# A change to a kernel

A Trainium2 kernel in raw Bass. Each change is traced through the code before it is run; then its result is given, and at the end why.

## The inputs

From the reference program:

~~~python
kernel_name = 'mk_early_fusion_d1_tok_img768_r4_0cab35'
~~~

The reference program's inputs, by name, type and shape:

~~~text
x: float32 [4, 3, 96, 96]
txt: float32 [4, 512, 192]
L0_tok_W: float32 [192, 768]
L0_tok_b: float32 [192]
L0_tok_class_token: float32 [1, 192]
L0_tok_pos_embedding: float32 [37, 192]
L0_attn_w_qkv: float32 [192, 576]
L0_attn_b_qkv: float32 [576]
L0_attn_w_out: float32 [192, 192]
L0_attn_b_out: float32 [192]
L0_attn_w_mem: float32 [192, 192]
L0_attn_b_mem: float32 [192]
L0_attn_memory: float32 [1, 64, 192]
L0_ffn_router_w: float32 [8, 192]
L0_ffn_w1: float32 [8, 192, 768]
L0_ffn_w2: float32 [8, 768, 192]
~~~

## The kernel

This version passes the check below. Parts that the changes do not touch are left out, as marked.

~~~python
from contextlib import ExitStack
import concourse.bass as bass
from concourse import mybir
from concourse.alu_op_type import AluOpType as ALU
F32 = mybir.dt.float32
BF16 = mybir.dt.bfloat16
U32 = mybir.dt.uint32
I32 = mybir.dt.int32
F32R = mybir.dt.float32r
ACT = mybir.ActivationFunctionType
AX = mybir.AxisListType.X
P = 128
B = 4
D = 192
DL = D - P
H, HD = 12, 16
NPATCH = 36
NIMG = NPATCH + 1
NTXT = 512
T = NIMG + NTXT
TT = 5
NT = B * TT
PD = 768
PC = PD // P
MEM = 64
GH = 4
G = H // GH
KQ = 6 * HD
KM = KQ + 4
KEYS = 5 * P
SIDE = 64
MROW = 32
QC = 183
NC = T // QC
VW = 32
NE, DFF, TOPK = 8, 768, 2
FC = DFF // P
SLOT_TILES = (B * T * TOPK + NE * (P - 1)) // P
EXP_TILES = (B * T + P - 1) // P
EPS = 1e-5
NROWS = B * T + P
XW = D + 2
EXP_ROWS = (EXP_TILES + 1) * P
EMPTY_TILE = NE * EXP_ROWS // P
FIRST_TILES = 18
AHEAD = 2
assert FIRST_TILES * P < 2 * (B - 1) * T - NE * (P - 1) + P
SW = 1536
Q_PARTS, K_PARTS = (0, 0, 0, 1, 1, 2), (0, 1, 2, 0, 1, 0)
QKC = 2 * D // P
CHUNKS_OF = ((0, 2), (2, 3))
R = 3
C_ID, C_TRI, C_ONE = 0, P, 2 * P
C_PREF = 3 * P
C_TAU = C_PREF + NE
C_K = C_TAU + SLOT_TILES
C_VALID = C_K + EXP_TILES
C_SEL = C_VALID + NT
C_ROW = C_SEL + NIMG
C_BASE = C_ROW + NT
C_FIRST = C_BASE + NE
C_PAD = C_FIRST + NE
C_N = C_PAD + XW
def rows_of(t):
    return P if t < TT - 1 else NIMG
def weight_chunks():
    cuts = lambda n: [(c, min(SW, n - c)) for c in range(0, n, SW)]
    up = [(w, c, n) for w in ("w1a", "w1b") for c, n in cuts(NE * DFF)]
    edges = [0, 8, 15, 21, 27, 34, 41, NE * FC]
    return up + [("w2", x * D, (y - x) * D) for x, y in zip(edges, edges[1:])]
CHUNKS = weight_chunks()
UP_CHUNKS = sum(w != "w2" for w, _, _ in CHUNKS)
EARLY = UP_CHUNKS + 3
LEAD = 8
PHASE = 0.42
ROOT_STEPS, TOP2_STEPS, SLOT_STEPS, TABLE_STEPS = 4, 4, 3, 4
ROOT_GUESS = 0x5F3759DF
WORK = {"xT": 0.3, "qk": 1.3, "v": 0.7, "split": 0.75, "stack": 0.5, "max": 0.8, "norm": 0.8, "attT": 0.3, "proj": 1.4,
        "ln2": 0.3, "ln2T": 0.3, "router": 0.4, "top2": 0.8, "chances": 0.3, "rank": 1.0, "slot": 0.8, "tiles": 0.8, "scatter": 0.1,
        "root": 0.6, "whi": 2.0, "wload": 0.5}
def plan():
    front = lambda b: [("ln1", b * TT), ("ln1", b * TT + 1), ("xT", b * TT)] + [s for t in range(TT + 1) for s in (
        ([("ln1", b * TT + t + 2)] if t + 2 < TT else []) +
        ([("xT", b * TT + t + 1)] if t + 1 < TT else []) +
        ([("qk", b * TT + t), ("v", b * TT + t)] + [("split", b * TT + t, x) for x in range(2)] if t < TT else []) +
        ([("stack", b * TT + t - 1, x) for x in range(2)] if 1 <= t else []))] + [("swap", b)]
    maxima = lambda g: [("max", g, t, j) for t in range(TT) for j in range(GH + 1 if t < TT - 1 else 3)] + [("negmax", g)]
    merge = lambda b: [s for t in range(TT + 4) for s in (
        ([("proj", b * TT + t - 4)] if 4 <= t else []) +
        ([("attT", b * TT + t - 2)] if 2 <= t < TT + 2 else []) +
        ([("norm", b * TT + t, l) for l in range(2)] if t < TT else []))]
    tiles = lambda which: [("tiles", which, x) for x in range(TABLE_STEPS)]
    gate = lambda b: [("root", b, x) for x in range(ROOT_STEPS)] + [s for t in range(TT + 4) for s in (
        ([("router", b * TT + t - 4)] if 4 <= t else []) +
        ([("ln2T", b * TT + t - 2)] if 2 <= t < TT + 2 else []) +
# ... lines 96 to 100 left out
    def spread(stages, start, end):
        cost = [WORK.get(s[0], 0.1) for s in stages]
        done = 0.0
        for s, c in zip(stages, cost):
            fill.append((start + (end - start) * (done + c / 2) / sum(cost), len(fill), s))
            done += c
# ... lines 107 to 116 left out
    last = (NG - G) * units
# ... lines 118 to 179 left out
    done = rounds + choose + rank
# ... lines 181 to 183 left out
            scatters = scatters[1:]
        if i >= FIRST_TILES - 6 and i < FIRST_TILES - 2:
            order += [("pad", x) for x in range(2 * (i - FIRST_TILES + 6), 2 * (i - FIRST_TILES + 7))]
        order += [("xload", i + 2), ("xT2", i + 2)] + (pieces[2 * i] if 2 * i < len(pieces) else [])
        order += [("down", i), ("total", i)] + (pieces[2 * i + 1] if 2 * i + 1 < len(pieces) else [])
        order += [("hid", i + 1), ("high", i + 1), ("low", i + 1), ("result", i), ("acc", i), ("up", i + 2), ("gelu", i + 2)]
    assert not scatters and 2 * FIRST_TILES >= len(pieces)
    return order
ORDER = plan()
JOBS = {"img": "D", "mem": "AA", "memT": "AA", "xT": "A", "qk": "A", "v": "A", "stack": "A", "max": "D",
        "maxT": "A", "norm": "D", "attT": "A", "proj": "D", "ln2T": "A", "router": "D", "rank": "D"}
def in_merge(s):
    return s[0] in ("norm", "attT", "proj") and s[1] >= NT - TT + AHEAD
def in_gate(s):
    return (s[0] in ("ln2T", "router") and s[1] >= NT - TT) or s == ("rank", B - 1)
MERGE_BANKS, GATE_BANKS = 4, 2
def ring_plan():
    place, drain, bank, after, last, count, nth = {}, {}, {}, {}, {}, {"A": 0, "D": 0}, [0, 0, 0]
    for s in [("mem",), ("img", 0), ("memT",)] + ORDER:
        for part, who in enumerate(JOBS.get(s[0], "")):
            key, which = s + (part,), 1 if in_merge(s) else 2 if in_gate(s) else 0
            count[who] += 1
            place[key] = len(place)
            drain[key] = (who, count[who])
            bank[key] = (nth[0] % R, R + nth[1] % MERGE_BANKS, R + nth[2] % GATE_BANKS)[which]
            nth[which] += 1
            after[key] = last.get(bank[key])
            last[bank[key]] = key
    return place, drain, bank, after, last
PLACE, DRAIN, BANK, AFTER, LAST = ring_plan()
def build(nc, a, out):
    ctx = ExitStack()
    sb = lambda name, shape, dt=F32: ctx.enter_context(nc.sbuf_tensor(name, shape, dt))
    sem = lambda name: ctx.enter_context(nc.semaphore(name))
    with ctx:
# ... lines 219 to 221 left out
        top = lambda name, shape, dt=F32: nc.sbuf_tensor(name, shape, dt, side="right")
# ... lines 223 to 237 left out
        oT_odd = ctx.enter_context(top("oT_odd", [P, G, 2, T]))
        rec = ctx.enter_context(top("rec", [P, 2, G, GH]))
        prod = ctx.enter_context(top("prod", [P, 2, G, GH, HD]))
        att = ctx.enter_context(top("att", [P, 2, D]))
        wout = [sb("wout_a", [P, D]), sb("wout_b", [DL + 1, D])]
        wr = [sb("wr_a", [P, NE]), sb("wr_b", [DL, NE])]
        stats = sb("stats", [P, NT, 6])
        mv = sb("mv", [P, NT, 2])
        ve = sb("ve", [P, NT])
        rn = sb("rn", [P, NT])
        rstd = sb("rstd", [P, NT])
        xT = [sb("xT_a", [P, 2, P]), sb("xT_b", [DL + 1, 2, P])]
        logit = sb("logit", [P, NT, NE])
        both = sb("both", [P, TT + 1, NE])
        sofar = sb("sofar", [P, NE])
        slot = sb("slot", [P, B, 2, TT], U32)
        taken = sb("taken", [P, NE])
        origin = sb("origin", [P, NE + 1])
        pad = sb("pad", [P, NE], I32)
        tex = sb("tex", [P, SLOT_TILES], I32)
        tile_of = sb("tile_of", [P, SLOT_TILES], I32)
        tag = sb("tag", [P, SLOT_TILES * 2])
        with ExitStack() as early:
            esb = lambda name, shape, dt=F32: early.enter_context(nc.sbuf_tensor(name, shape, dt))
            patchT = esb("patchT", [P, PC, B, NIMG])
            tokw = esb("tokw", [P, PC, D])
            clsb = esb("clsb", [2, D])
            pos = esb("pos", [NIMG, D])
            wmem = [esb("wmem_a", [P, D]), esb("wmem_b", [DL + 1, D])]
            memT = [esb("memT_a", [P, MEM]), esb("memT_b", [DL + 1, MEM])]
            koff = esb("koff", [KM - KQ, KEYS])
            koffb = esb("koffb", [KM - KQ, KEYS], BF16)
            wqkv = [esb("wqkv_a", [P, 3 * D]), esb("wqkv_b", [DL + 1, 3 * D])]
            qst, kst, val = [[], []], [[], []], [None, None]
            val[0] = esb("val0", [P, 6, H, VW])
            for j in range(G):
                qst[0].append(esb(f"qst0_{j}", [P, GH, T], BF16))
                kst[0].append(esb(f"kst0_{j}", [P, GH, KEYS], BF16))
            qk = esb("qk", [P, 2, 2 * D])
            qkp = esb("qk_parts", [P, 2, 3, 2 * D], BF16)
            rest = esb("rest", [P, 2 * D])
            partsT = esb("partsT", [P, QKC, 3, KEYS], BF16)
            oT_even = esb("oT_even", [P, G, 2, T])
            for j in range(G):
                qst[1].append(esb(f"qst1_{j}", [P, GH, T], BF16))
                kst[1].append(esb(f"kst1_{j}", [P, GH, KEYS], BF16))
            val[1] = esb("val1", [P, 6, H, VW])
            mx = esb("mx", [P, 2, TT, GH])
            mt = esb("mt", [P, 2, TT, GH, 2])
            mp = esb("mp", [P, 2, TT, GH, 4], BF16)
            mrow = esb("mrow", [MROW + 8, T], BF16)
            pr = esb("pr", [P, 3, 2, 2 * QC])
            stage = esb("stage", [P, 2, SW])
        oT = [oT_even, oT_odd]
        oh = sb("oh", [P, 2, TT, NE])
        w8 = sb("w8", [P, TT, NE])
        w8b = sb("w8b", [P, TT, NE])
        posn = sb("posn", [P, TT, NE])
        place = sb("place", [P, 2, TT, NE])
        m12 = sb("m12", [P, 2, TT])
        dd = sb("dd", [P, TT])
        gsum = sb("gsum", [P, TT])
        gw = sb("gw", [P, 2, TT])
        slotf = sb("slotf", [P, 2, TT])
        here = sb("here", [P, NE])
        count = sb("count", [P, NE])
# ... lines 304 to 312 left out
        with nc.sbuf_tensor("w1a_raw", [P, NE * DFF], F32) as w1a_raw:
# ... lines 314 to 317 left out
        with nc.sbuf_tensor("w2_raw", [P, NE * FC, 2, D], F32) as w2_raw:
            pass
        w2 = sb("w2", [P, NE * FC, 2, D], F32R)
        psS = ctx.enter_context(nc.psum_tensor("psS", [P, 2, 2, 512], F32))
        psO = ctx.enter_context(nc.psum_tensor("psO", [P, 512], F32))
        rings = ctx.enter_context(nc.psum_tensor("rings", [P, R, 512], F32))
        ring = [rings[:, i, :] for i in range(R)]
        swap = nc.dram_tensor("parts_transposed", (B, 2 * D, 3, KEYS), BF16, kind="Internal").ap()
        slots = nc.dram_tensor("slots", (NE * EXP_ROWS + P, XW), F32, kind="Internal").ap()
        ld_cst, ld_img, ld_first, ld_txt, ld_qkv, ld_mem, ld_out = (sem(n) for n in (
            "ld_cst", "ld_img", "ld_first_txt", "ld_txt", "ld_qkv", "ld_mem", "ld_out"))
        ld_w = [sem(f"ld_weights{k}") for k in range(len(CHUNKS))]
        s_whi, s_wlo, s_wlo_late = sem("s_weights_high"), sem("s_weights_low"), sem("s_late_weights_low")
        s_hst_last = sem("s_last_residual_stored")
        s_hst, s_padst = sem("s_residual_stored"), sem("s_empty_rows_stored")
        s_ring = sem("s_ring")
        s_dr = {"A": sem("s_drain_act"), "D": sem("s_drain_dve")}
        s_chain = sem("s_chain")
        s_const = sem("s_const")
        s_xn = sem("s_xn")
        s_split = sem("s_split")
        s_memsplit = sem("s_memsplit")
        s_koff, s_koffst = sem("s_koff"), sem("s_koff_placed")
        s_swap = sem("s_swap_stored")
        s_load = [sem(f"s_stacked_group{j}") for j in range(G)]
        s_neg = sem("s_neg")
# ... lines 344 to 355 left out
        s_half = sem("s_y_half")
        s_xh = sem("s_slot_xT_high")
        s_x = [sem("s_slot_x_even"), sem("s_slot_x_odd")]
        s_mx, s_mxT = sem("s_slot_xT_ps"), sem("s_slot_xT")
        s_h, s_g, s_hTp = sem("s_hidden"), sem("s_gelu"), sem("s_hiddenT_ps")
        s_hThi, s_hT = sem("s_hiddenT_high"), sem("s_hiddenT")
        s_y, s_ysum, s_ysb = sem("s_y"), sem("s_y_sum"), sem("s_y_sbuf")
        s_acc = sem("s_accumulated")
        W = DFF // 2
        N_CONST = 17
        banks = ring + [psS[:, buf, half, :] for buf in (1, 0) for half in range(2)]
        def bank(key):
            return banks[BANK[key]]
        def drain_of(eng, key):
            who, n = DRAIN[key]
            eng.wait_ge(s_dr[who], n)
        def job_free(eng, key):
            if AFTER[key] is not None:
                drain_of(eng, AFTER[key])
            elif BANK[key] >= R:
                eng.wait_ge(s_exp, B * G * NC * TT)
        def job_done(eng, key):
            eng.wait_ge(s_ring, PLACE[key] + 1)
        def drained(eng, key):
            drain_of(eng, key)
        def spare(b):
            return b - 1 if b else 2
        def second(b, t):
            return xw[:, spare(b) * TT + t, :]
        def group_rows(j):
            return slice(j * GH, (j + 1) * GH)
        def low_part(eng, k, half):
            w, c, n = CHUNKS[k]
            if w == "w2":
                x0, x1 = ((0, n // D // 2), (n // D // 2, n // D))[half]
                blocks = slice(c // D + x0, c // D + x1)
                return eng.tensor_tensor(w2[:, blocks, 1, :], w2_raw[:, blocks, 1, :], w2[:, blocks, 0, :], ALU.subtract)
            n //= 2
            c += half * n
            if w == "w1a":
                return eng.tensor_tensor(w1a[1][:, c:c + n], w1a_raw[:, c:c + n], w1a[0][:, c:c + n], ALU.subtract)
            return eng.tensor_tensor(w1b[DL:P, c:c + n], stage[DL:P, k % 2, half * n:(half + 1) * n], w1b[DL:P, c:c + n], ALU.subtract)
        block = ctx.enter_context(nc.Block())
        @block.sync
        def _(sp):
            sp.dma_start(cst[:], a["cst"]).then_inc(ld_cst, 16)
            def load(dst, src, done):
                sp.dma_start(dst[0][:], a[src][0:P, :]).then_inc(done, 16)
                sp.dma_start(dst[1][:], a[src][P:P + dst[1].shape[0], :]).then_inc(done, 16)
            def load_text(b, done):
                sp.dma_start(h_all[:, b * TT:b * TT + TT - 1, :],
                             a["txt"][b].rearrange("(t p) d -> p t d", p=P)).then_inc(done, 16)
            sp.dma_start(koff[:], a["koff"]).then_inc(ld_mem, 16)
            load(memT, "memT", ld_mem)
            load(wmem, "wmem", ld_mem)
# ... lines 411 to 420 left out
            def row_load(i):
# ... lines 422 to 435 left out
                sp.dma_start(tag[:, 2 * i:2 * i + 2], rows_x[:, D:XW]).then_inc(s_x[i % 2], 16)
            sp.wait_ge(s_koff, 1)
            for sl in range(2):
                for j in range(G):
                    sp.dma_start(kst[sl][j][KQ:KM, :, :],
                                 koffb[:].rearrange("p (o k) -> p o k", o=1).to_broadcast([KM - KQ, GH, KEYS])).then_inc(s_koffst, 16)
            for s in ORDER:
                if s[0] == "swap":
# ... lines 444 to 470 left out
                elif s[0] == "pad":
                    e = s[1]
                    sp.wait_ge(s_pad, 1)
                    first = sp.value_load(pad[0:1, e:e + 1], min_val=0, max_val=NE * EXP_ROWS - P)
                    sp.dma_start(slots[bass.ds(first, P), :], empty).then_inc(s_padst, 16)
                elif s[0] == "xload":
                    row_load(s[1])
                elif s[0] == "wload":
# ... lines 479 to 494 left out
                    if w == "w1b":
                        for half in range(2):
                            sp.dma_start(stage[half * DL:(half + 1) * DL, k % 2, 0:n],
                                         a["w1"][P:D, c:c + n]).then_inc(done, 16)
                    elif w == "w1a":
                        sp.dma_start(w1a_raw[:, c:c + n], a["w1"][0:P, c:c + n]).then_inc(done, 16)
                    else:
                        sp.dma_start(w2_raw[:, c // D:(c + n) // D, 1, :],
                                     a["w2"][:, c:c + n].rearrange("p (x d) -> p x d", d=D)).then_inc(done, 16)
            for i in range(FIRST_TILES + 2, SLOT_TILES):
                row_load(i)
        @block.gpsimd
        def _(pool):
            fills = [f for v in val for f in (
                (v[:], 0.0), (v[:, 0:TT - 1, :, HD:HD + 1], 1.0),
                (v[0:NIMG, TT - 1:TT, :, HD:HD + 1], 1.0), (v[MEM:P, TT:TT + 1, :, HD:HD + 1], 1.0))] + [
                     (xT[1][DL:DL + 1, :, :], 1.0), (qk[0:MEM, 0, 0:D], 0.0), (mv[:], 1.0), (mx[:], 0.0),
                     (mt[:], 0.0), (logit[:], 0.0), (both[:], 0.0), (sofar[:], 0.0), (origin[:], 4.0 * EMPTY_TILE)]
            for k, (dst, v) in enumerate(fills):
                pool.memset(dst, v).then_inc(s_const, 1)
                pool.wait_ge(s_const, k + 1)
            def accumulate(i):
                if i == 0:
                    pool.wait_ge(s_hst, 16 * ((B - 1) * TT + 1))
                elif i == FIRST_TILES:
                    pool.wait_ge(s_hst_last, 16 * TT)
                pool.wait_ge(s_ysb, i + 1)
                if i >= 1:
                    pool.wait_ge(s_acc, 16 * i)
                pool.indirect_dma_start(
                    out=out, out_offset=bass.IndirectOffsetOnAxis(ap=tag[:, 2 * i:2 * i + 1].bitcast(U32), axis=0),
                    in_=yb[:, i % 2, :], in_offset=None, compute_op=ALU.add).then_inc(s_acc, 16)
            for s in ORDER:
                if s[0] == "scatter":
                    b, t = s[1:]
                    n = rows_of(t)
                    if t == 0:
                        pool.wait_ge(s_slot, b + 1)
                        pool.wait_ge(s_x2, TT * (b + 1))
                    for c, src in ((0, xw[0:n, b * TT + t, :]), (1, second(b, t)[0:n])):
                        pool.indirect_dma_start(
                            out=slots, out_offset=bass.IndirectOffsetOnAxis(ap=slot[0:n, b, c, t:t + 1], axis=0),
                            in_=src, in_offset=None).then_inc(s_scat if b < B - 1 else s_scat_last, 16)
                elif s[0] == "acc":
                    accumulate(s[1])
            for i in range(FIRST_TILES, SLOT_TILES):
                accumulate(i)
            pool.wait_ge(s_acc, 16 * SLOT_TILES)
        @block.scalar
        def _(act):
            def transposed(dst, key, buf, n):
                job_done(act, key)
                act.activation(dst[0][:, buf, 0:n], bank(key)[:, 0:n], ACT.Copy)
                act.activation(dst[1][0:DL, buf, 0:n], bank(key)[0:DL, P:P + n], ACT.Copy).then_inc(s_dr["A"], 1)
            def hidden_steps(act):
                def gelu(i):
                    act.wait_ge(s_h, i + 1)
                    if isinstance(i, int) and i == 0:
                        act.wait_ge(s_hst, 16 * ((B - 1) * TT + 1))
                    act.activation(hg[:].rearrange("p (a f) -> p a f", a=2), psS[:, 0, :, 0:W], ACT.Gelu_apprx_tanh).then_inc(s_g, 1)
                def high(i):
                    act.wait_ge(s_hTp, i + 1)
                    for half in range(2):
                        act.activation(hTh[:, half * W:(half + 1) * W], ring[1 + half][:, 0:W], ACT.Copy).then_inc(s_hThi, 1)
                def result(i, cur):
                    act.wait_ge(s_ysum, i + 1)
                    act.wait_ge(s_acc, 16 * i - 16) if not isinstance(i, int) or i >= 2 else None
                    act.activation(yb[:, cur, :], ysum[:], ACT.Copy, scale=tag[:, bass.ds(2 * i + 1, 1)]).then_inc(s_ysb, 1)
                return gelu, high, result
            act.dma_start(tokw[:], a["tokw"]).then_inc(ld_img, 16)
            act.dma_start(patchT[:], a["patchT"]).then_inc(ld_img, 16)
            act.dma_start(clsb[:], a["clsb"]).then_inc(ld_img, 16)
            act.dma_start(pos[:], a["pos"]).then_inc(ld_img, 16)
            act.wait_ge(s_const, N_CONST)
            job_done(act, ("mem", 0))
            act.activation(qk[0:MEM, 0, D:2 * D], bank(("mem", 0))[0:MEM, 0:D], ACT.Copy).then_inc(s_dr["A"], 1)
            job_done(act, ("mem", 1))
            for sl in range(2):
                ins = act.activation(val[sl][MEM:P, TT, :, 0:HD],
                                     bank(("mem", 1))[MEM:P, 0:D].rearrange("p (h d) -> p h d", h=H), ACT.Copy)
            ins.then_inc(s_dr["A"], 1)
            act.activation(koffb[:], koff[:], ACT.Copy).then_inc(s_koff, 1)
            def transposed_parts(key, x, n, col):
                c0, c1 = CHUNKS_OF[x]
                job_done(act, key)
                src = bank(key)[:].bitcast(BF16)[:, 0:(c1 - c0) * 3 * P].rearrange("p (x t) -> p x t", t=P)
                dst = partsT[:, c0:c1].rearrange("p c s t -> p (c s) t")
                ins = act.activation(dst[:, :, col:col + n], src[:, :, 0:n], ACT.Copy)
                if n == NIMG:
                    ins = act.activation(dst[:, :, T:KEYS - MEM], src[:, :, 0:KEYS - MEM - T], ACT.Copy)
                ins.then_inc(s_dr["A"], 1)
            for x in range(2):
                transposed_parts(("memT", x), x, MEM, KEYS - MEM)
            gelu_of, high_of, result_of = hidden_steps(act)
            for s in ORDER:
                kind = s[0]
                if kind in ("xT", "attT", "ln2T"):
                    i = s[1]
                    n = rows_of(i % TT)
                    transposed(xT, s + (0,), i % 2, n)
                    if kind == "ln2T":
                        if i >= TT:
                            act.wait_ge(s_scat, 16 * 2 * TT * (i // TT))
                        act.activation(second(i // TT, i % TT)[0:n, 0:D], xn[0:n, i, :], ACT.Copy).then_inc(s_x2, 1)
                elif kind == "qk":
                    i = s[1]
                    n = rows_of(i % TT)
                    job_done(act, s + (0,))
                    if i >= 2:
                        act.wait_ge(s_split, 2 * (i - 2) + 1)
                    else:
                        act.wait_ge(s_memsplit, 1)
                    act.activation(qk[0:n, i % 2, :], bank(s + (0,))[0:n, 0:2 * D], ACT.Copy).then_inc(s_dr["A"], 1)
                elif kind == "v":
                    b, t = divmod(s[1], TT)
# ... lines 610 to 613 left out
                    act.activation(val[b % 2][0:n, t, :, 0:HD],
                                   bank(s + (0,))[0:n, 0:D].rearrange("p (h d) -> p h d", h=H), ACT.Copy).then_inc(s_dr["A"], 1)
                elif kind == "stack":
                    b, t = divmod(s[1], TT)
# ... lines 618 to 620 left out
                elif kind == "maxT":
# ... lines 622 to 625 left out
                    for r in (0, MROW):
                        ins = act.activation(mrow[r:r + 8, :], bank(s + (0,))[:].bitcast(BF16)[r:r + 8, 0:T], ACT.Copy)
                    ins.then_inc(s_dr["A"], 1)
                    drained(act, s + (0,))
                    act.sem_inc(s_mrow, 1)
# ... lines 631 to 636 left out
                elif kind == "keep":
# ... lines 638 to 643 left out
                    act.activation(oT[b % 2][:, g % G, :, q * QC:(q + 1) * QC],
                                   psO[:, 0:2 * QC].rearrange("p (l q) -> p l q", l=2), ACT.Copy).then_inc(s_keep, 1)
                elif kind == "chances":
                    act.wait_ge(s_shift, 2 * s[1] + 2)
# ... lines 648 to 677 left out
        def _(pe):
            def group(dst, pairs, **kw):
                for n, (l, r) in enumerate(pairs):
                    ins = pe.matmul(dst, l, r, start=(n == 0), stop=(n == len(pairs) - 1), **kw)
                return ins
            def transpose2(dst, src, n):
                pe.transpose(dst[:, 0:n], src[:, 0:P], ident[0:n, 0:n])
                return pe.transpose(dst[0:DL, P:P + n], src[:, P:D], ident[0:n, 0:n])
            def load_expert(i):
                return pe.value_load(tex[0:1, bass.ds(i, 1)], min_val=0, max_val=NE - 1)
            def slot_T(i, cur, pair):
                if isinstance(i, int) and i == 0:
                    drain_of(pe, LAST[0])
                pe.wait_ge(s_mxT, i) if not isinstance(i, int) or i >= 1 else None
                pe.wait_ge(s_x[cur], 48 * (pair + 1))
                pe.transpose(ring[0][:, 0:P], mx_in[:, cur, 0:P], ident)
                pe.transpose(ring[0][:, P:2 * P], mx_in[:, cur, P:2 * P], ident).then_inc(s_mx, 1)
# ... lines 695 to 707 left out
            def hidden_T(i):
                if isinstance(i, int) and i == 0:
                    drain_of(pe, LAST[1])
                    drain_of(pe, LAST[2])
                pe.wait_ge(s_g, i + 1)
                for c in range(FC):
                    ins = pe.transpose(ring[1 + c // 3][:, (c % 3) * P:(c % 3 + 1) * P], hg[:, c * P:(c + 1) * P], ident)
                ins.then_inc(s_hTp, 1)
# ... lines 716 to 731 left out
            def image(b):
                key = ("img", b, 0)
                job_free(pe, key)
                group(bank(key)[0:NIMG, 0:D], [(cst[0:2, C_SEL:C_SEL + NIMG], clsb[:])] +
                      [(patchT[:, k, b, :], tokw[:, k, :]) for k in range(PC)]).then_inc(s_ring, 1)
            pe.wait_ge(ld_mem, 80)
            for c, rows in enumerate((slice(0, MEM), slice(MEM, P))):
                key = ("mem", c)
                job_free(pe, key)
                group(bank(key)[rows, 0:D], [(memT[k][:], wmem[k][:]) for k in range(2)]).then_inc(s_ring, 1)
            pe.wait_ge(ld_img, 64)
            image(0)
            pe.wait_ge(s_memsplit, 1)
            def transpose_parts(key, x, buf, n):
                c0, c1 = CHUNKS_OF[x]
                job_free(pe, key)
                for c in range(c0, c1):
                    for part in range(3):
                        at_col = ((c - c0) * 3 + part) * P
                        ins = pe.transpose(bank(key)[:].bitcast(BF16)[:, at_col:at_col + n],
                                           qkp[0:n, buf, part, c * P:(c + 1) * P], identb[0:n, 0:n])
                ins.then_inc(s_ring, 1)
            for x in range(2):
                transpose_parts(("memT", x), x, 0, MEM)
            pe.wait_ge(ld_qkv, 32)
            pe.wait_ge(ld_out, 64)
            for s in ORDER:
                kind = s[0]
                if JOBS.get(kind):
                    i = s[1]
                    b, t = divmod(i, TT)
                    n = rows_of(t)
                if kind == "img":
                    image(s[1])
                elif kind == "xT2":
# ... lines 767 to 774 left out
                    hidden_T(s[1])
                elif kind == "down":
                    down(s[1], load_expert(s[1]))
                elif kind == "xT":
                    pe.wait_ge(s_xn, i + 1)
                    job_free(pe, s + (0,))
                    transpose2(bank(s + (0,)), xn[0:n, i, :], n).then_inc(s_ring, 1)
                elif kind in ("qk", "v"):
                    drained(pe, ("xT", i, 0))
                    lhs = (xT[0][:, i % 2, 0:n], xT[1][:, i % 2, 0:n])
                    c0, c1 = (0, 2 * D) if kind == "qk" else (2 * D, 3 * D)
                    job_free(pe, s + (0,))
                    group(bank(s + (0,))[0:n, 0:c1 - c0],
                          [(lhs[k], wqkv[k][:, c0:c1]) for k in range(2)]).then_inc(s_ring, 1)
                elif kind == "stack":
                    pe.wait_ge(s_split, 2 * i + 2)
                    transpose_parts(s + (0,), s[2], i % 2, n)
                elif kind == "max":
                    _, g, t, j = s
                    n, sl = rows_of(t), g // G % 2
                    if t == 0 and j == 0:
                        pe.wait_ge(s_load[g % G], 16 * 2 * 6 * (g // G + 1))
                    job_free(pe, s + (0,))
# ... lines 798 to 805 left out
                    for x, r, c, k0, k1 in products:
                        ins = pe.matmul(bank(s + (0,))[r:r + n, c:c + k1 - k0], qst[sl][g % G][0:KQ, x, t * P:t * P + n],
                                        kst[sl][g % G][0:KQ, x, k0:k1], start=True, stop=True)
                    ins.then_inc(s_ring, 1)
                elif kind == "maxT":
                    g = s[1]
                    pe.wait_ge(s_neg, g + 1)
                    job_free(pe, s + (0,))
                    for t in range(TT):
                        n = rows_of(t)
                        for half in range(2):
                            r, j = (0, 2 * half) if t < TT - 1 else (SIDE * half, 0)
                            ins = pe.transpose(bank(s + (0,))[:].bitcast(BF16)[MROW * half:MROW * half + 8, t * P:t * P + n],
                                               mp[r:r + n, g % 2, t, j:j + 2].rearrange("p j c -> p (j c)"),
                                               identb[r:r + n, r:r + n])
                    ins.then_inc(s_ring, 1)
                elif kind == "score":
                    n = s[1]
# ... lines 824 to 857 left out
                elif kind == "norm":
# ... lines 859 to 862 left out
                    for g in range(G):
                        ins = pe.transpose(bank(s + (0,))[0:n, g * P:(g + 1) * P],
                                           oT[b % 2][:, g, l, t * P:t * P + n], ident)
                    ins.then_inc(s_ring, 1)
                elif kind == "attT":
                    pe.wait_ge(s_att, i + 1)
                    job_free(pe, s + (0,))
                    transpose2(bank(s + (0,)), att[0:n, i % 2, :], n).then_inc(s_ring, 1)
                elif kind == "proj":
                    drained(pe, ("attT", i, 0))
                    job_free(pe, s + (0,))
                    group(bank(s + (0,))[0:n, 0:D], [(xT[k][:, i % 2, 0:n], wout[k][:]) for k in range(2)]).then_inc(s_ring, 1)
                elif kind == "ln2T":
                    pe.wait_ge(s_ln2, i + 1)
                    job_free(pe, s + (0,))
                    transpose2(bank(s + (0,)), xn[0:n, i, :], n).then_inc(s_ring, 1)
                elif kind == "router":
                    drained(pe, ("ln2T", i, 0))
                    job_free(pe, s + (0,))
                    group(bank(s + (0,))[0:n, 0:NE],
                          [(xT[0][:, i % 2, 0:n], wr[0][:]), (xT[1][0:DL, i % 2, 0:n], wr[1][:])]).then_inc(s_ring, 1)
                elif kind == "rank":
                    b = s[1]
# ... lines 886 to 892 left out
                    for t in range(TT):
                        ins = pe.matmul(bank(s + (0,))[:, (t + 1) * NE:width], ones,
                                        both[:, t:t + 1, :].to_broadcast([P, TT - t, NE]), start=False, stop=(t == TT - 1))
                    ins.then_inc(s_ring, 1)
            with pe.Fori(FIRST_TILES // 2, SLOT_TILES // 2 - 1) as pair:
                for u in range(2):
# ... lines 899 to 908 left out
        def _(dve):
            steps = [0]
            def link(ins):
                steps[0] += 1
                ins.then_inc(s_chain, 1)
                dve.wait_ge(s_chain, steps[0])
            def root(n0, n1, step):
                v, r, t = ve[:, n0:n1], rstd[:, n0:n1], rn[:, n0:n1]
                if step == 0:
                    dve.wait_ge(s_chain, steps[0])
                    link(dve.tensor_scalar(v, mv[:, n0:n1, 1], EPS, None, ALU.add))
                    link(dve.tensor_scalar(t.bitcast(I32), v.bitcast(I32), 1, None, ALU.logical_shift_right))
                    link(dve.tensor_scalar(r.bitcast(I32), t.bitcast(I32), -1.0, float(ROOT_GUESS), ALU.mult, ALU.add))
                else:
                    link(dve.scalar_tensor_tensor(out=t, in0=r, scalar=-0.5, in1=r, op0=ALU.mult, op1=ALU.mult))
                    link(dve.tensor_tensor(t, t, v, ALU.mult))
                    link(dve.scalar_tensor_tensor(out=r, in0=t, scalar=1.5, in1=r, op0=ALU.add, op1=ALU.mult))
            def normalise(i):
                n = rows_of(i % TT)
                return dve.tensor_scalar(xn[0:n, i, :], h_all[0:n, i, :], mv[0:n, i, 0:1], rstd[0:n, i:i + 1],
                                         ALU.subtract, ALU.mult)
            def moments(i):
                n = rows_of(i % TT)
                link(dve.bn_stats(stats[0:n, i, :], h_all[0:n, i, :]))
                dve.bn_aggr(mv[0:n, i, :], stats[0:n, i, :]).then_inc(s_chain, 1)
                steps[0] += 1
            def split(step, n, buf):
                high, middle, low = (qkp[0:n, buf, part, :] for part in range(3))
                if step == 0:
                    link(dve.tensor_copy(high, qk[0:n, buf, :]))
                    return dve.tensor_tensor(rest[0:n, :], qk[0:n, buf, :], high, ALU.subtract)
                link(dve.tensor_copy(middle, rest[0:n, :]))
                return dve.tensor_tensor(low, rest[0:n, :], middle, ALU.subtract)
            dve.wait_ge(ld_cst, 16)
            link(dve.tensor_copy(identb[:], ident))
            dve.wait_ge(s_const, N_CONST)
            def image(b):
                job_done(dve, ("img", b, 0))
                dve.tensor_tensor(h_all[0:NIMG, b * TT + TT - 1, :], bank(("img", b, 0))[0:NIMG, 0:D], pos[:],
                                  ALU.add).then_inc(s_dr["D"], 1)
                drained(dve, ("img", b, 0))
            wide = lambda x: x.rearrange("p (i o) -> p i o", o=1).to_broadcast([P, TT, NE])
            pref = cst[:, C_PREF:C_PREF + NE].rearrange("p (o e) -> p o e", o=1).to_broadcast([P, TT, NE])
            def top2(b, step):
# ... lines 953 to 970 left out
                else:
                    link(dve.tensor_tensor(place[:, 0], oh[:, 0], oh[:, 1], ALU.add))
                    dve.tensor_tensor(both[:, 0:TT, :], place[:, 0], wide(cst[:, C_VALID + b * TT:C_VALID + (b + 1) * TT]),
                                      ALU.mult).then_inc(s_hot, 1)
                    dve.tensor_tensor(w8[:], first, wide(m12[:, 0, :]), ALU.subtract).then_inc(s_shift, 1)
                    dve.tensor_tensor(dd[:], m12[:, 1, :], m12[:, 0, :], ALU.subtract).then_inc(s_shift, 1)
            def positions(b):
                job_done(dve, ("rank", b, 0))
                rank = bank(("rank", b, 0))[:, 0:(TT + 1) * NE].rearrange("p (t e) -> p t e", e=NE)
                first = cst[:, C_BASE:C_BASE + NE].rearrange("p (o e) -> p o e", o=1).to_broadcast([P, TT, NE])
                if b >= B - 2:
                    link(dve.tensor_copy(count[:], rank[:, TT, :]))
                dve.tensor_tensor(posn[:], rank[:, 0:TT, :], first, ALU.add).then_inc(s_dr["D"], 1)
            def find_slots(b, step):
                tiles = slice(b * TT, (b + 1) * TT)
# ... lines 986 to 1047 left out
            def slot_T(i):
                dve.wait_ge(s_mx, i + 1)
                dve.tensor_copy(xh[:], ring[0][:, 0:2 * P]).then_inc(s_xh, 1)
                dve.wait_ge(s_xh, i + 1)
                dve.tensor_tensor(xl[:], ring[0][:, 0:2 * P], xh[:], ALU.subtract).then_inc(s_mxT, 1)
            def low(i):
                for half in range(2):
                    cols = slice(half * W, (half + 1) * W)
                    dve.wait_ge(s_hThi, 2 * i + 1 + half)
                    dve.tensor_tensor(hTl[:, cols], ring[1 + half][:, 0:W], hTh[:, cols], ALU.subtract).then_inc(s_hT, 1)
            def total(i):
                dve.wait_ge(s_y, i + 1)
                dve.wait_ge(s_ysb, i) if not isinstance(i, int) or i >= 1 else None
                dve.tensor_copy(ysum[:], psO[:, D:2 * D]).then_inc(s_half, 1)
                dve.wait_ge(s_half, i + 1)
                dve.tensor_tensor(ysum[:], psO[:, 0:D], ysum[:], ALU.add).then_inc(s_ysum, 1)
# ... lines 1064 to 1074 left out
                root(0, TT, step)
            dve.wait_ge(ld_txt, 16 * (B - 1))
            for s in ORDER:
                kind = s[0]
                if kind in ("chances", "scatter", "wload", "whi", "swap", "xload", "pad", "up", "gelu", "hid", "high", "down", "result", "acc"):
                    continue
                i = s[1]
                b, t = divmod(i, TT)
                n = rows_of(t)
                if kind == "img":
                    image(i)
                elif kind == "moments":
                    moments(i)
                elif kind == "first":
                    for step in range(ROOT_STEPS):
                        root(TT, NT, step)
                elif kind == "ln1":
                    normalise(i).then_inc(s_xn, 1)
                elif kind == "split":
                    if s[2] == 0:
                        drained(dve, ("qk", i, 0))
# ... lines 1096 to 1098 left out
                elif kind == "max":
# ... lines 1100 to 1111 left out
                    else:
                        ins = dve.tensor_reduce(mt[0:n, g % 2, t], bank(s + (0,))[0:n, :].rearrange("p (j l k) -> p j l k", j=GH, l=2), AX, ALU.max)
                    ins.then_inc(s_dr["D"], 1)
                elif kind == "negmax":
                    g = s[1]
                    u = g % 2
                    drained(dve, ("max", g, TT - 1, 2, 0))
                    if g >= 2:
                        dve.wait_ge(s_ring, PLACE[("maxT", g - 2, 0)] + 1)
                    link(dve.tensor_tensor(mt[:, u, :, :, 0], mx[:, u], mt[:, u, :, :, 0], ALU.max))
                    m = mt[:, u].rearrange("p t j l -> p (t j) l")
                    parts = mp[:, u].rearrange("p t j (l c) -> p (t j) l c", c=2)
                    link(dve.tensor_scalar(parts[:, :, :, 0], m, -1.0, None, ALU.mult))
                    dve.scalar_tensor_tensor(out=parts[:, :, :, 1], in0=m, scalar=-1.0, in1=parts[:, :, :, 0],
                                             op0=ALU.mult, op1=ALU.subtract).then_inc(s_neg, 1)
                elif kind == "norm":
                    u, l = i % 2, s[2]
# ... lines 1129 to 1131 left out
                    r = rec[0:n, l].rearrange("p g (j o) -> p g j o", o=1).to_broadcast([n, G, GH, HD])
                    dve.tensor_tensor(prod[0:n, l], src[:, :, :, 0:HD], r, ALU.mult).then_inc(s_dr["D"], 1)
                    if l == 0:
                        continue
                    if i >= 2:
                        dve.wait_ge(s_ring, PLACE[("attT", i - 2, 0)] + 1)
                    drained(dve, s + (0,))
                    dve.tensor_tensor(att[0:n, u, :], prod[0:n, 0].rearrange("p g j d -> p (g j d)"),
                                      prod[0:n, 1].rearrange("p g j d -> p (g j d)"), ALU.add).then_inc(s_att, 1)
                    dve.wait_ge(s_att, i + 1)
                elif kind == "proj":
                    job_done(dve, s + (0,))
                    dve.tensor_tensor(h_all[0:n, i, :], bank(s + (0,))[0:n, 0:D], h_all[0:n, i, :], ALU.add).then_inc(s_dr["D"], 1)
                    drained(dve, s + (0,))
                    moments(i)
# ... lines 1147 to 1155 left out
                elif kind == "router":
                    job_done(dve, s + (0,))
                    dve.tensor_copy(logit[0:n, i, :], bank(s + (0,))[0:n, 0:NE]).then_inc(s_dr["D"], 1)
                elif kind == "top2":
                    top2(i, s[2])
# ... lines 1161 to 1179 left out
def kernel(x, txt, L0_tok_W, L0_tok_b, L0_tok_class_token, L0_tok_pos_embedding, L0_attn_w_qkv, L0_attn_b_qkv,
# ... lines 1181 to 1212 left out
    koff = np.zeros((KM - KQ, KEYS), np.float32)
    koff[0:2, 0:KEYS - MEM] = 1
    koff[2:4, KEYS - MEM:KEYS] = 1
    mem = f(L0_attn_memory)[0]
# ... lines 1217 to 1233 left out
    ins, aps = {}, {}
    for name, v in arrays.items():
        v = np.ascontiguousarray(v)
        ins["in_" + name] = v
        aps[name] = nc.dram_tensor("in_" + name, v.shape, mybir.dt.from_np(v.dtype), kind="ExternalInput").ap()
    out = nc.dram_tensor("out", (NROWS, D), F32, kind="ExternalOutput").ap()
# ... lines 1240 to 1243 left out
~~~

## The check

Each version is built for the chip and then run in the instruction-level simulator with its race detector on. The run must end, and the outputs must be finite and agree with the reference within bounds. A version can fail by a data race, a semaphore race, a deadlock, NaN or inf, wrong values, a read of memory that it has not written, or a refusal by the build. The simulator fills memory that was never written with NaN and refuses most reads of bytes that still belong to an earlier tile.

## Change 1, to the kernel above

~~~diff
--- before.py
+++ after.py
@@ -75,14 +75,16 @@
 PHASE = 0.42
 ROOT_STEPS, TOP2_STEPS, SLOT_STEPS, TABLE_STEPS = 4, 4, 3, 4
 ROOT_GUESS = 0x5F3759DF
-WORK = {"xT": 0.3, "qk": 1.3, "v": 0.7, "split": 0.75, "stack": 0.5, "max": 0.8, "norm": 0.8, "attT": 0.3, "proj": 1.4,
+WORK = {"xT": 0.3, "xlow": 0.3, "qk": 1.3, "v": 0.7, "split": 0.75, "stack": 0.5, "max": 0.8, "norm": 0.8, "attT": 0.3, "proj": 1.4,
         "ln2": 0.3, "ln2T": 0.3, "router": 0.4, "top2": 0.8, "chances": 0.3, "rank": 1.0, "slot": 0.8, "tiles": 0.8, "scatter": 0.1,
         "root": 0.6, "whi": 2.0, "wload": 0.5}
 def plan():
-    front = lambda b: [("ln1", b * TT), ("ln1", b * TT + 1), ("xT", b * TT)] + [s for t in range(TT + 1) for s in (
+    front = lambda b: [("ln1", b * TT), ("ln1", b * TT + 1), ("xT", b * TT), ("xlow", b * TT)] + [s for t in range(TT + 1) for s in (
         ([("ln1", b * TT + t + 2)] if t + 2 < TT else []) +
         ([("xT", b * TT + t + 1)] if t + 1 < TT else []) +
-        ([("qk", b * TT + t), ("v", b * TT + t)] + [("split", b * TT + t, x) for x in range(2)] if t < TT else []) +
+        ([("qk", b * TT + t), ("v", b * TT + t)] if t < TT else []) +
+        ([("xlow", b * TT + t + 1)] if t + 1 < TT else []) +
+        ( [("split", b * TT + t, x) for x in range(2)] if t < TT else []) +
         ([("stack", b * TT + t - 1, x) for x in range(2)] if 1 <= t else []))] + [("swap", b)]
     maxima = lambda g: [("max", g, t, j) for t in range(TT) for j in range(GH + 1 if t < TT - 1 else 3)] + [("negmax", g)]
     merge = lambda b: [s for t in range(TT + 4) for s in (
@@ -190,7 +192,7 @@
     assert not scatters and 2 * FIRST_TILES >= len(pieces)
     return order
 ORDER = plan()
-JOBS = {"img": "D", "mem": "AA", "memT": "AA", "xT": "A", "qk": "A", "v": "A", "stack": "A", "max": "D",
+JOBS = {"img": "D", "mem": "AA", "memT": "AA", "xT": "L", "qk": "A", "v": "A", "stack": "A", "max": "D",
         "maxT": "A", "norm": "D", "attT": "A", "proj": "D", "ln2T": "A", "router": "D", "rank": "D"}
 def in_merge(s):
     return s[0] in ("norm", "attT", "proj") and s[1] >= NT - TT + AHEAD
@@ -198,7 +200,7 @@
     return (s[0] in ("ln2T", "router") and s[1] >= NT - TT) or s == ("rank", B - 1)
 MERGE_BANKS, GATE_BANKS = 4, 2
 def ring_plan():
-    place, drain, bank, after, last, count, nth = {}, {}, {}, {}, {}, {"A": 0, "D": 0}, [0, 0, 0]
+    place, drain, bank, after, last, count, nth = {}, {}, {}, {}, {}, {"A": 0, "D": 0, "L": 0}, [0, 0, 0]
     for s in [("mem",), ("img", 0), ("memT",)] + ORDER:
         for part, who in enumerate(JOBS.get(s[0], "")):
             key, which = s + (part,), 1 if in_merge(s) else 2 if in_gate(s) else 0
@@ -246,6 +248,8 @@
         ve = sb("ve", [P, NT])
         rn = sb("rn", [P, NT])
         rstd = sb("rstd", [P, NT])
+        with ExitStack() as same:
+            xT_high = [same.enter_context(nc.sbuf_tensor("xT_a_high", [P, 2, P], F32R))]
         xT = [sb("xT_a", [P, 2, P]), sb("xT_b", [DL + 1, 2, P])]
         logit = sb("logit", [P, NT, NE])
         both = sb("both", [P, TT + 1, NE])
@@ -263,11 +267,17 @@
             tokw = esb("tokw", [P, PC, D])
             clsb = esb("clsb", [2, D])
             pos = esb("pos", [NIMG, D])
-            wmem = [esb("wmem_a", [P, D]), esb("wmem_b", [DL + 1, D])]
-            memT = [esb("memT_a", [P, MEM]), esb("memT_b", [DL + 1, MEM])]
-            koff = esb("koff", [KM - KQ, KEYS])
+            with ExitStack() as first:
+                fsb = lambda name, shape, dt=F32: first.enter_context(nc.sbuf_tensor(name, shape, dt))
+                wmem = [fsb("wmem_a", [P, D]), fsb("wmem_b", [DL + 1, D])]
+                memT = [fsb("memT_a", [P, MEM]), fsb("memT_b", [DL + 1, MEM])]
+                koff = fsb("koff", [KM - KQ, KEYS])
+            wqkv_high = [esb("wqkv_a_high", [P, 3 * D], F32R), esb("wqkv_b_high", [DL + 1, 3 * D], F32R)]
             koffb = esb("koffb", [KM - KQ, KEYS], BF16)
-            wqkv = [esb("wqkv_a", [P, 3 * D]), esb("wqkv_b", [DL + 1, 3 * D])]
+            with ExitStack() as first:
+                wqkv = [first.enter_context(nc.sbuf_tensor("wqkv_a", [P, 3 * D], F32)),
+                        first.enter_context(nc.sbuf_tensor("wqkv_b", [DL + 1, 3 * D], F32))]
+            wqkv_low = [esb("wqkv_a_low", [P, 3 * D], F32R), esb("wqkv_b_low", [DL + 1, 3 * D], F32R)]
             qst, kst, val = [[], []], [[], []], [None, None]
             val[0] = esb("val0", [P, 6, H, VW])
             for j in range(G):
@@ -288,6 +298,8 @@
             mrow = esb("mrow", [MROW + 8, T], BF16)
             pr = esb("pr", [P, 3, 2, 2 * QC])
             stage = esb("stage", [P, 2, SW])
+            xT_low = [esb("xT_a_low", [P, 2, P], F32R), esb("xT_b_low", [DL, 2, P], F32R)]
+            xT_high.append(esb("xT_b_high", [DL + 1, 2, P], F32R))
         oT = [oT_even, oT_odd]
         oh = sb("oh", [P, 2, TT, NE])
         w8 = sb("w8", [P, TT, NE])
@@ -331,7 +343,8 @@
         s_hst_last = sem("s_last_residual_stored")
         s_hst, s_padst = sem("s_residual_stored"), sem("s_empty_rows_stored")
         s_ring = sem("s_ring")
-        s_dr = {"A": sem("s_drain_act"), "D": sem("s_drain_dve")}
+        s_dr = {"A": sem("s_drain_act"), "D": sem("s_drain_dve"), "L": sem("s_drain_low")}
+        s_xhigh, s_wqhigh, s_wqlow = sem("s_x_high"), sem("s_wqkv_high"), sem("s_wqkv_low")
         s_chain = sem("s_chain")
         s_const = sem("s_const")
         s_xn = sem("s_xn")
@@ -362,7 +375,7 @@
         s_y, s_ysum, s_ysb = sem("s_y"), sem("s_y_sum"), sem("s_y_sbuf")
         s_acc = sem("s_accumulated")
         W = DFF // 2
-        N_CONST = 17
+        N_CONST = 1 + 17
         banks = ring + [psS[:, buf, half, :] for buf in (1, 0) for half in range(2)]
         def bank(key):
             return banks[BANK[key]]
@@ -508,7 +521,7 @@
             fills = [f for v in val for f in (
                 (v[:], 0.0), (v[:, 0:TT - 1, :, HD:HD + 1], 1.0),
                 (v[0:NIMG, TT - 1:TT, :, HD:HD + 1], 1.0), (v[MEM:P, TT:TT + 1, :, HD:HD + 1], 1.0))] + [
-                     (xT[1][DL:DL + 1, :, :], 1.0), (qk[0:MEM, 0, 0:D], 0.0), (mv[:], 1.0), (mx[:], 0.0),
+                     (xT[1][DL:DL + 1, :, :], 1.0), (xT_high[1][DL:DL + 1, :, :].bitcast(F32), 1.0), (qk[0:MEM, 0, 0:D], 0.0), (mv[:], 1.0), (mx[:], 0.0),
                      (mt[:], 0.0), (logit[:], 0.0), (both[:], 0.0), (sofar[:], 0.0), (origin[:], 4.0 * EMPTY_TILE)]
             for k, (dst, v) in enumerate(fills):
                 pool.memset(dst, v).then_inc(s_const, 1)
@@ -542,10 +555,10 @@
             pool.wait_ge(s_acc, 16 * SLOT_TILES)
         @block.scalar
         def _(act):
-            def transposed(dst, key, buf, n):
+            def transposed(dst, key, buf, n, done):
                 job_done(act, key)
                 act.activation(dst[0][:, buf, 0:n], bank(key)[:, 0:n], ACT.Copy)
-                act.activation(dst[1][0:DL, buf, 0:n], bank(key)[0:DL, P:P + n], ACT.Copy).then_inc(s_dr["A"], 1)
+                act.activation(dst[1][0:DL, buf, 0:n], bank(key)[0:DL, P:P + n], ACT.Copy).then_inc(done, 1)
             def hidden_steps(act):
                 def gelu(i):
                     act.wait_ge(s_h, i + 1)
@@ -585,13 +598,17 @@
                 ins.then_inc(s_dr["A"], 1)
             for x in range(2):
                 transposed_parts(("memT", x), x, MEM, KEYS - MEM)
+            act.wait_ge(ld_qkv, 32)
+            act.wait_ge(s_koff, 1)
+            act.activation(wqkv_high[0][:], wqkv[0][:], ACT.Copy)
+            act.activation(wqkv_high[1][:], wqkv[1][:], ACT.Copy).then_inc(s_wqhigh, 1)
             gelu_of, high_of, result_of = hidden_steps(act)
             for s in ORDER:
                 kind = s[0]
                 if kind in ("xT", "attT", "ln2T"):
                     i = s[1]
                     n = rows_of(i % TT)
-                    transposed(xT, s + (0,), i % 2, n)
+                    transposed(*((xT_high, s + (0,), i % 2, n, s_xhigh) if kind == "xT" else (xT, s + (0,), i % 2, n, s_dr["A"])))
                     if kind == "ln2T":
                         if i >= TT:
                             act.wait_ge(s_scat, 16 * 2 * TT * (i // TT))
@@ -753,7 +770,7 @@
                 ins.then_inc(s_ring, 1)
             for x in range(2):
                 transpose_parts(("memT", x), x, 0, MEM)
-            pe.wait_ge(ld_qkv, 32)
+            pe.wait_ge(s_wqlow, 1)
             pe.wait_ge(ld_out, 64)
             for s in ORDER:
                 kind = s[0]
@@ -781,11 +798,13 @@
                     transpose2(bank(s + (0,)), xn[0:n, i, :], n).then_inc(s_ring, 1)
                 elif kind in ("qk", "v"):
                     drained(pe, ("xT", i, 0))
-                    lhs = (xT[0][:, i % 2, 0:n], xT[1][:, i % 2, 0:n])
                     c0, c1 = (0, 2 * D) if kind == "qk" else (2 * D, 3 * D)
                     job_free(pe, s + (0,))
                     group(bank(s + (0,))[0:n, 0:c1 - c0],
-                          [(lhs[k], wqkv[k][:, c0:c1]) for k in range(2)]).then_inc(s_ring, 1)
+                          [x for k, rows in enumerate((P, DL)) for x in (
+                              (xT_high[k][:, i % 2, 0:n], wqkv_high[k][:, c0:c1]),
+                              (xT_high[k][:, i % 2, 0:n], wqkv_low[k][:, c0:c1]),
+                              (xT_low[k][:, i % 2, 0:n], wqkv_high[k][0:rows, c0:c1]))]).then_inc(s_ring, 1)
                 elif kind == "stack":
                     pe.wait_ge(s_split, 2 * i + 2)
                     transpose_parts(s + (0,), s[2], i % 2, n)
@@ -1081,7 +1100,18 @@
                 i = s[1]
                 b, t = divmod(i, TT)
                 n = rows_of(t)
-                if kind == "img":
+                if kind == "xlow":
+                    if i == 0:
+                        dve.wait_ge(s_wqhigh, 1)
+                        for k in range(2):
+                            ins = dve.tensor_tensor(wqkv_low[k][:], wqkv[k][:], wqkv_high[k][:], ALU.subtract)
+                        ins.then_inc(s_wqlow, 1)
+                    key = ("xT", i, 0)
+                    dve.wait_ge(s_xhigh, i + 1)
+                    dve.tensor_tensor(xT_low[0][:, i % 2, 0:n], bank(key)[:, 0:n], xT_high[0][:, i % 2, 0:n], ALU.subtract)
+                    dve.tensor_tensor(xT_low[1][:, i % 2, 0:n], bank(key)[0:DL, P:P + n],
+                                      xT_high[1][0:DL, i % 2, 0:n], ALU.subtract).then_inc(s_dr["L"], 1)
+                elif kind == "img":
                     image(i)
                 elif kind == "moments":
                     moments(i)
~~~

### Trace

1. The diff, in order.
- `WORK`, `front`: new stage `xlow`. It follows `xT` for tile 0, and otherwise follows `qk`,`v` of the tile before.
- `JOBS["xT"]` goes from "A" to "L"; `ring_plan` counts "L".
- `xT_high[0]` takes the address of `xT_a`.
- `wmem`, `memT`, `koff` share bytes with `wqkv_high`; `wqkv` shares with `wqkv_low`.
- `xT_low` and `xT_high[1]` are new after `stage`.
- Semaphores: `s_dr["L"]`, `s_xhigh`, `s_wqhigh`, `s_wqlow`. `N_CONST` is 18, with one more memset.
- ACT: `transposed` takes a semaphore; weight high parts are added.
- PE: waits for `s_wqlow`; `qk`/`v` become six F32R matmuls.
- DVE: `xlow` branch.

2. Constants. The old fills are 2 × 4 + 9 = 17; the memset of `xT_high[1][DL:DL + 1]` makes 18. It equals `1 + 17`. The row that carries the bias is therefore written under its new name before ACT and DVE pass `wait_ge(s_const, N_CONST)`.

3. Overlaid weights. First block per partition: 768 + 768 + 256 + 256 + 2560 = 4608 bytes. `wqkv_high` is 2 × 2304 = 4608, so `koffb` is not covered. Does the high copy overwrite live input? ACT has passed `job_done(act, ("mem", 1))`, so the matmuls that read `wmem` and `memT` are complete, and `act.wait_ge(s_koff, 1)` covers `koff`. `ld_qkv` at 32 covers the source. Closed.

4. `wqkv_low` lies exactly on `wqkv`, so the subtract is in place with equal steps. The Trainium skill's VectorE page gives `tensor_tensor` no 2-port mode, so no second-half write runs ahead of the reads. `wait_ge(s_wqhigh, 1)` orders the ACT writes. The two subtracts touch different tensors; the increment on the last follows in-order execution. PE waits for `s_wqlow` before the loop. `xlow` 0 increments it before it waits for `s_xhigh`, so the front of batch 0 alone makes no cycle. Whether an `img` stage precedes it is in the partly omitted `plan`.

5. Shapes. High × high and high × low have 128 and 65 rows. Low × high has `xT_low[1]` with 64 rows against `wqkv_high[k][0:rows]`, also 64. All six operand pairs are F32R, and the outputs are at most 384 fp32 columns, within one bank. One `start` and one `stop` form the group. The odd stationary width 37 for F32R is not settled by the Trainium skill.

6. Semaphore counts. `xT` i has drain ("L", i + 1), since tiles enter in order. ACT increments `s_xhigh` once per tile, DVE waits `i + 1` and increments L once. "A" no longer counts xT, and `transposed` no longer increments it for xT. The counts agree for i = 0, 7 and 19.

7. Buffer reuse. `xT_low[i % 2]` is rewritten by `xlow` i. Its old readers, `qk`/`v` i−2, precede transpose i on PE; ACT waited for that transpose before `s_xhigh`. DVE hence writes later. `xT_high` closes likewise through `job_done`. The `attT` use of the shared `xT_a` keeps the same transpose-to-`v` window as before; `xlow` sits inside it.

8. PSUM occupancy. Formerly ACT freed the bank of `xT` right after the transpose. Now `job_free` of the next job in that bank waits for L, which DVE gives only when its own program reaches `xlow`. R = 3. Can DVE be stuck earlier on a job that needs that bank?

9. Batch 0 by hand: `xT 1` in bank k, `qk 0` in k+1, `v 0` in k+2, then `xlow 1`, `split 0`, `xT 2` in k. PE waits for L = 2 at `xT 2`. DVE needs only `s_xhigh` 2 at `xlow 1`, which ACT gives. A later tile: `xT 3`, `qk 2`, `v 2`, `xlow 3`, `split 2`, `stack 1` twice. The first stack waits for L = 4, already reachable. The front by itself is live with exactly two jobs between.

10. Later batches. `spread` appends stages with fractional positions to a common `fill`, so a front is mixed with other streams. `maxima(g)` has 4 × 5 + 3 = 23 `max` jobs, each drained by DVE, in the same three banks; `norm` and `proj` are also "D". A front tile costs about .1 + .3 + 1.3 + .7 + .3 + 1.5 + 1.0 = 5.2, of which about 2.3 lies between the midpoints of `xT i+1` and `xlow i+1`. That is over 40% of a tile's time.

11. Take the order `xT i+1` (bank k), `qk i` (k+1), `v i` (k+2), `max` (k), `xlow i+1`. PE at `max` calls `job_free`, which waits for L = i + 2. DVE reaches `max` first and must have PE's matmul before it can drain it; only after that does it reach `xlow i+1`. Neither moves. The same holds for `xT`, `max`, `qk`, `max`: the second `max` is the third job after `xT`.

12. Which mixes survive? `xT, max, qk, v, xlow`: `v` takes bank k and stalls, but DVE drains `max` and reaches `xlow`. Also `xT, max, max, qk`: DVE drains both. Only a D job third or later after `xT` and before `xlow` closes the cycle. `xlow` was placed behind two ring jobs already, so one `max` after `v` suffices. Nothing in `ring_plan` or `job_free` prevents it; the bank is plain round robin over ORDER.

13. Does the overlap occur? `mx` and `mp` have two slots by `g % 2`, so maxima for later groups run during earlier groups, while the front of the next batch is also filler there. With 23 jobs per group and a front of five tiles over up to three groups, several `max` jobs per tile are expected, and a gap of 40% would catch some in three batches. The exact windows are in the partly omitted `plan`.

14. Remaining places. The new buffers add 3072 bytes after `stage`; the weight loads' guards are omitted, and the last front is far ahead of the late chunks. `xlow` falls through harmlessly in the other engines' printed branches.

15. Weighing. Values, counts and overlays hold. The fault met first is the circular wait between PE's `job_free` on an undrained `xT` bank and DVE's `max` ahead of `xlow`. It is fixed by ORDER, not by timing, and rests on interleaving that the printed lines make likely but do not fully show. The forecast is a deadlock.

Verdict before the run: it deadlocks (chance of passing: 36 in 100).

### Result

The version deadlocked.

~~~text
DeadlockException: Deadlock detected!
simulate(): machine quiescent with 11 timeline(s) still parked — deadlock:
  Core 0: PE waits for DVE, DVE waits for PE.
  The program has branches, so an instruction said to be still to come may never run.
  Core 0: PE is stuck at I-3776 (Matmult, kernel.py:826): s_drain_low (Sem131) is 6 and must be >= 7. DVE I-10615 (TensorTensor, kernel.py:1112) would add 1, but comes 2 instructions after I-10612, where DVE is stuck; 13 more instructions would add to it.
  Core 0: DVE is stuck at I-10612 (TensorReduce, kernel.py:1141): s_ring (Sem128) is 75 and must be >= 76. PE I-3776 (Matmult, kernel.py:826) would add 1, but PE is stuck at it; 444 more instructions would add to it.
  Core 0: PL is stuck at I-1672 (EventSemaphore, just before kernel.py:548): s_slot (Sem159) is 0 and must be >= 1. DVE I-11256 (EventSemaphore, just before kernel.py:1027) would add 1, but comes 358 instructions after I-10612, where DVE is stuck; 3 more instructions would add to it.
  Core 0: ACT is stuck at I-2115 (Activation, ker
~~~

## Trying a fix

Step 11 found it. PE's `job_free` for a `max` job needs `s_drain_low` at 7, the drain of `xT` 6; DVE waits in an earlier-reached `max` for `s_ring` 76, which that stuck Matmult gives, two instructions before the `xlow` subtract. The message's ACT entry is cut.

~~~diff
--- before.py
+++ after.py
@@ -76,14 +76,12 @@
 ROOT_STEPS, TOP2_STEPS, SLOT_STEPS, TABLE_STEPS = 4, 4, 3, 4
 ROOT_GUESS = 0x5F3759DF
-WORK = {"xT": 0.3, "xlow": 0.3, "qk": 1.3, "v": 0.7, "split": 0.75, "stack": 0.5, "max": 0.8, "norm": 0.8, "attT": 0.3, "proj": 1.4,
+WORK = {"xT": 0.3, "qk": 1.3, "v": 0.7, "split": 0.75, "stack": 0.5, "max": 0.8, "norm": 0.8, "attT": 0.3, "proj": 1.4,
         "ln2": 0.3, "ln2T": 0.3, "router": 0.4, "top2": 0.8, "chances": 0.3, "rank": 1.0, "slot": 0.8, "tiles": 0.8, "scatter": 0.1,
         "root": 0.6, "whi": 2.0, "wload": 0.5}
 def plan():
-    front = lambda b: [("ln1", b * TT), ("ln1", b * TT + 1), ("xT", b * TT), ("xlow", b * TT)] + [s for t in range(TT + 1) for s in (
+    front = lambda b: [("ln1", b * TT), ("ln1", b * TT + 1), ("xT", b * TT)] + [s for t in range(TT + 1) for s in (
         ([("ln1", b * TT + t + 2)] if t + 2 < TT else []) +
         ([("xT", b * TT + t + 1)] if t + 1 < TT else []) +
-        ([("qk", b * TT + t), ("v", b * TT + t)] if t < TT else []) +
-        ([("xlow", b * TT + t + 1)] if t + 1 < TT else []) +
-        ( [("split", b * TT + t, x) for x in range(2)] if t < TT else []) +
+        ([("qk", b * TT + t), ("v", b * TT + t)] + [("split", b * TT + t, x) for x in range(2)] if t < TT else []) +
         ([("stack", b * TT + t - 1, x) for x in range(2)] if 1 <= t else []))] + [("swap", b)]
     maxima = lambda g: [("max", g, t, j) for t in range(TT) for j in range(GH + 1 if t < TT - 1 else 3)] + [("negmax", g)]
@@ -1101,5 +1099,5 @@
                 b, t = divmod(i, TT)
                 n = rows_of(t)
-                if kind == "xlow":
+                if kind == "xT":
                     if i == 0:
                         dve.wait_ge(s_wqhigh, 1)
~~~

DVE now drains each `xT` at that stage's own place in `ORDER`, so no later ring job can stand before the drain. `ORDER` is again the passing kernel's. Tile i still overwrites `xT_low` only after `v` i−2, through PE's transpose and ACT's `s_xhigh`. Counts stay 20. The remaining risks are a left-out DVE branch for `xT`, and late weight loads over the new buffers whose guards are not printed; both look small. Chance of passing: 82 in 100.

The patched version passed the check.

The run confirms that draining `xT` at its own place in `ORDER` ends the circular wait, with the F32R parts kept; the patched version was not run on a chip. It cures the fault and gives up the separate `xlow` stage, so DVE may now wait for ACT's copy where `qk` and `v` stood between. "an earlier-reached `max`" is the same `max` job at which PE stands.

## Why change 1 failed

A drain that other jobs wait for must come, in its engine's program, before that engine waits for any job that PE runs at or behind the next job in the same bank. Here the next job in the bank was itself a `max`; a `max` behind a stalled `qk` or `v` closes the same cycle from another bank. The rule follows from `job_free` on PE and the round robin of three banks in `ring_plan`. Before the change ACT drained `xT` at its own stage, so DVE's place in its program did not matter.

The code fixes both queues and waits, so a chip would hang as well, which matches the unsatisfiable waits of the Trainium skill's hang page.

The trace in hindsight. Step 11 decided it and holds. The recounts hold too: 18 constants, 4608 bytes on each overlay, 3072 new bytes, 5.2 units a tile with 2.3 in the gap.

Steps 10 and 13 rested on the partly omitted `plan` for the real interleaving; the failing run settles that it occurs, already in batch 1. The message does not show whether the jobs between were exactly `qk` and `v`. The open point of step 5, an odd F32R stationary width, causes no refusal by the build, and the patched version passed with it; its behaviour on a chip was not tried.

To carry over. When a ring bank's drain moves to another in-order engine, find in the merged order the next job that takes the bank, and check that before its new drain stage the engine waits for neither that job nor any job behind it, whatever their banks. Count the ring jobs between the two, those of interleaved streams included.
